# A change to a kernel

A Trainium2 kernel in raw Bass. Each change is traced through the code before it is run; then its result is given, and at the end why.

## The inputs

From the reference program:

~~~python
kernel_name = 'mk_sandwich_d1_jaxref_r4_68d77b'
~~~

The reference program's inputs, by name, type and shape:

~~~text
L0_attn_x: float32 [2, 4096, 256]
L0_attn_W_in: float32 [256, 1024]
L0_attn_conv_w: float32 [512, 1, 4]
L0_attn_conv_b: float32 [512]
L0_attn_W_xproj: float32 [512, 48]
L0_attn_W_dt: float32 [16, 512]
L0_attn_b_dt: float32 [512]
L0_attn_A_log: float32 [512, 16]
L0_attn_D_skip: float32 [512]
L0_attn_W_out: float32 [512, 256]
L0_ffn_router: float32 [256, 8]
L0_ffn_experts_gate: float32 [8, 256, 128]
L0_ffn_experts_up: float32 [8, 256, 128]
L0_ffn_experts_down: float32 [8, 128, 256]
L0_ffn_shared_gate: float32 [256, 256]
L0_ffn_shared_up: float32 [256, 256]
L0_ffn_shared_down: float32 [256, 256]
~~~

## The kernel

This version passes the check below. Parts that the changes do not touch are left out, as marked.

~~~python
from contextlib import ExitStack
import concourse.bass as bass
from concourse import mybir
class Stage:
    def __init__(self, sem, per):
        self.sem, self.per = sem, per
    def at(self, chunk, k=None):
        value = chunk * self.per + (self.per if k is None else k)
        return max(value, 0)
def mamba_moe_kernel(nc, x, w_in, conv_w, conv_b, w_xproj, w_dt, b_dt, a_log, d_skip, w_out,
                     router, e_gate, e_up, e_down, s_gate, s_up, s_down, out):
    f32 = mybir.dt.float32
    ALU, ACT, X = mybir.AluOpType, mybir.ActivationFunctionType, mybir.AxisListType.X
    P = 128
    BATCH, LENGTH, DM = x.shape
    DI, TAPS = conv_w.shape[0], conv_w.shape[2]
    NS = a_log.shape[1]
    RANK = w_dt.shape[0]
    E = router.shape[1]
    T = 512
    NT = T // P
    KM = DM // P
    J = DI // P
    SH = s_gate.shape[1] // P
    F = SH + E
    CHUNKS = BATCH * LENGTH // T
    EPS = 1e-5
    ROW_B, ROW_DT, ROW_C, ROW_K = 0, 32, 64, 96
    XD_ROWS = ROW_C + NS
    HTS = 2
    DAS = 2
    HS = 3
    with ExitStack() as ctx:
        def sb(name, shape, dt=f32):
            return ctx.enter_context(nc.sbuf_tensor(name, shape, dt))
        def ps(name):
            return ctx.enter_context(nc.psum_tensor(name, [P, 512], f32))
        def stage(name, per):
            return Stage(ctx.enter_context(nc.semaphore(name)), per)
        WIN = sb("w_in_sb", [P, KM, 2 * DI])
        WG = sb("w_gate_sb", [P, KM, F, P])
        WU = sb("w_up_sb", [P, KM, F, P])
        WD = sb("w_down_sb", [P, F, DM])
        WO = sb("w_out_sb", [P, J, DM])
        WX = sb("w_xproj_sb", [P, J, XD_ROWS])
        WDT = sb("w_dt_sb", [P, DI])
        WR = sb("router_sb", [P, KM, E])
        CW = sb("conv_w_sb", [P, J, TAPS])
        CB_ = sb("conv_b_sb", [P, J])
        BDT = sb("b_dt_sb", [P, J])
        DSK = sb("d_skip_sb", [P, J])
        ANEG = sb("a_neg", [P, J, NS])
        EPS4, HALF4, ONE = sb("eps", [P, NT]), sb("minus_half", [P, NT]), sb("one", [P, 1])
        MINUS4 = sb("minus_one", [P, NT])
        VE = {w: sb(f"var_eps_{w}", [P, NT]) for w in ("xa", "o", "x1", "y")}
        IDN = sb("ident", [P, P])
        RANKS = sb("ranks", [P, E])
        XA = sb("xa", [P, NT, DM])
        ZB = sb("z_buf", [P, J, T])
        XN = ZB[:, 0:2, :].rearrange("p j t -> p (j t)").rearrange("p (a d) -> p a d", a=NT)
        XT = ZB[:, 2:4, :]
        HALO = sb("halo", [P, BATCH, J, TAPS - 1])
        HEAD = sb("head", [P, J, TAPS - 1])
        HEAD1, HEAD2 = sb("head1", [P, J, 2]), sb("head2", [P, J, 1])
        U = sb("u", [P, 2, J, T])
        YD = sb("y_d", [P, J, T])
        SZ = sb("silu_z", [P, 2, J, T])
        DL = sb("delta", [P, 2, J, T])
        DU = sb("delta_u", [P, J, T])
        XD = sb("x_dbl", [P, 2, T])
        CT = sb("c_t", [P, 2, NT, NS])
        BB = sb("b_rows", [P, 2, T])
        BU = sb("d_bu", [P, 4, 2, T])
        H = sb("h", [P, HS, J, T])
        CARRY = sb("carry", [P, BATCH, NS, J])
        YT = sb("y_t", [P, NT, DI])
        XR = sb("xr", [P, NT, DM])
        X1T = sb("x1_t", [P, KM, T])
        TG = sb("silu_gate", [P, 2, T])
        HF = sb("hidden", [P, 2, T])
        UP = sb("up", [P, 2, T])
        CB = sb("coef_rows", [P, 2, T])
        ST = {w: sb(f"stats_{w}", [P, NT, 6]) for w in ("xa", "o")}
        ST["x1"] = ST["y"] = ST["o"]
        MV = {w: sb(f"mean_var_{w}", [P, NT, 2]) for w in ("xa", "o", "x1", "y")}
        RS = {w: sb(f"rstd_{w}", [P, NT]) for w in ("xa", "o", "x1", "y")}
        MR = {w: sb(f"mean_rstd_{w}", [P, NT]) for w in ("xa", "o", "x1", "y")}
        R_SMALL = sb("r_small", [P, 4, NT])
        RMAX, RSUM, RINV, R1 = (R_SMALL[:, i, :] for i in range(4))
        RM = sb("r_mask", [P, NT, E])
        COEF = sb("coef", [P, NT, E])
        B_ROWS = nc.dram_tensor("b_rows_hbm", [2, NS, T], f32).ap()
        K_ROWS = nc.dram_tensor("coef_rows_hbm", [2, E, T], f32).ap()
        HT = [ps(f"ht{i}") for i in range(HTS)]
        DN = [ps("dn0"), ps("dn1")]
        RP, RQ, RL = (DN[0][:, 64 + 32 * i:64 + 32 * i + NT * E].rearrange("p (a e) -> p a e", a=NT)
                      for i in range(3))
        DA = [ps(f"d_a{i}") for i in range(DAS)]
        RING = [ps("ring0"), ps("ring1")]
        const_ld, xa_ld = stage("const_ld", 0), stage("xa_ld", 16)
        xr_ld, out_st = stage("xr_ld", 16), stage("out_st", 16)
        bb_ld = [stage(f"bb{i}_ld", 16 * NS // 2) for i in range(2)]
        cb_ld = [stage(f"cb{i}_ld", 16 * E // 2) for i in range(2)]
        b_out, k_out = stage("b_out", 16), stage("k_out", 16)
        zeroed, ident_made, consts = stage("zeroed", 0), stage("ident_made", 0), stage("consts", 0)
        a_exp, ffn_ld = stage("a_exp", 0), stage("ffn_ld", 0)
        ht_full = stage("ht_full", NT * NS)
        full = {w: stage(f"{w}_full", n) for w, n in dict(
            yd=J, xt=KM, xin=J, z=J, x1t=KM, gt=F, up=F, cf=1, xd=1, ct=1, dl=J).items()}
        o_full, rt_full = stage("o_full", NT), stage("rt_full", NT)
        down = stage("down", F)
        ex = stage("ex", NS * J)
        yd, y_first, xt = stage("yd", J), stage("y_first", NT), stage("xt", KM)
        rstd = {w: stage(f"rstd_{w}_s", 2) for w in ("xa", "o", "x1", "y")}
        softplus = stage("softplus", J)
        halo = stage("halo_s", J)
        x1t, tg, up = stage("x1t_s", KM), stage("tg_s", F), stage("up_s", F)
        rex, cff = stage("rex", 1), stage("cff", 1)
        xd, ct = stage("xd_s", 1), stage("ct_s", 1)
        tap0 = stage("tap0", J)
        shift = {w: stage(f"shift_{w}", n) for w, n in dict(xa=2, o=1, x1=2, y=3).items()}
        stream = stage("stream", NT)
        scan, add_c, carry = stage("scan", NS * J), stage("add_c", (NS - 1) * NT), stage("carry_s", NS)
        stats = {w: stage(f"stats_{w}_s", 2 * NT) for w in ("xa", "o", "x1", "y")}
        norm = {w: stage(f"norm_{w}", NT) for w in ("xa", "x1")}
        resid = {w: stage(f"resid_{w}", NT) for w in ("o", "y")}
        y_gate = stage("y_gate", J)
        conv, u_s, sz = stage("conv", J * TAPS), stage("u_s", J), stage("sz", J)
        RT_STEPS = 18
        rt = stage("rt", RT_STEPS)
        bu = stage("bu", 2 * NS)
        hf = stage("hf", SH + 2 * E)
        du = stage("du", J)
        head = stage("head_s", 6)
        def hf_done(k):
            return k + 1 if k < SH else SH + 2 * (k + 1 - SH)
        def up_used(k):
            return k + 1 if k < SH else hf_done(k) - 1
        SLOTS = NS * NT
        XIN_PE, TAP0_ACT, CONV = (5, 5, 8, 9), (5, 6, 9, 10), (7, 8, 10, 12)
        YD_PE, YD_DVE, Y_GATE, OUT_PE = 3, 4, 5, (6, 6, 7, 7)
        X1_NORM, X1T_PE, ROUTER_PE, GATE_PE, PAIR = 11, 12, (13, 13, 14, 14), 15, 9
        ROUTE_DVE, ROUTE_EXP, XA_STATS = (16, 18, 19), 16, (28, 33, 37, 46)
        XD_PE, CF_PE, CT_PE = 20, 21, 47
        DL_PE, DL_ACT = (29, 30, 38, 39), (31, 31, 40, 40)
        DU_POOL = (58, 58, 60, 60)
        Z_PE = (57, 58, 60, 61)
        SILU = {9: [("u", 0), ("u", 1)], 14: [("u", 2), ("u", 3)], 59: [("z", 0), ("z", 1)], 62: [("z", 2), ("z", 3)]}
        def yd_bank(j):
            return RING[j] if j < 2 else DN[j - 2]
        def added(c, q):
            if q < NT:
                return y_first.sem, y_first.at(c, q + 1)
            return add_c.sem, add_c.at(c, q - NT + 1)
        def gate_slot(f):
            return GATE_PE + PAIR * (f // 2) + f % 2
        def silu_slot(f):
            return GATE_PE + PAIR * (f // 2) + 2
        def up_slot(f):
            return gate_slot(f) + 3
        def hf_slot(f):
            return gate_slot(f) + 5
        def down_slot(f):
            return gate_slot(f) + 8
        MIDDLE = ([("xd", 1, 0, 0), ("cf", -1, 0, 1)], [("dl", 1, 0, 0), ("dl", 1, 1, 1)],
                  [("dl", 1, 2, 0), ("dl", 1, 3, 1)], [("ct", 1, 0, 0)], [])
        RING_USE = [("xt", 1, 0, 0), ("xt", 1, 1, 1)]
        RING_USE += [("yd", -1, j, j) for j in range(2)] + [("xin", 1, j, j % 2) for j in range(J)]
        for pair in range(F // 2):
            RING_USE += [(what, -1, 2 * pair + i, i) for what in ("gt", "up") for i in range(2)] + MIDDLE[pair]
        RING_USE += [("z", 1, j, j % 2) for j in range(J)]
        ring_free = {"yd": (yd, 1), "xt": (xt, 1), "xin": (conv, TAPS), "z": (sz, 1),
                     "gt": (tg, 1), "up": (up, 1), "cf": (cff, 1), "xd": (xd, 1), "ct": (ct, 1),
                     "dl": (softplus, 1)}
        def ring_place(what, k):
            return next(i for i, use in enumerate(RING_USE) if use[0] == what and use[2] == k)
        def ring_bank(what, k):
            return RING[RING_USE[ring_place(what, k)][3]]
        def ring_user_before(s, lo, what, k):
            at = ring_place(what, k)
            back, bank = 0, RING_USE[at][3]
            while lo - back >= -2:
                at -= 1
                if at < 0:
                    at, back = len(RING_USE) - 1, back + 1
                before, part, kb, bank_before = RING_USE[at]
                if bank_before == bank and 0 <= lo - back + part < CHUNKS:
                    freed, per = ring_free[before]
                    return freed.sem, freed.at(s - back + part, per * (kb + 1))
            return xt.sem, 0
        def run(body):
            for s in range(-2, CHUNKS + 2):
                body(s, s, s % 2)
        def parts(lo):
            return exists(lo), exists(lo - 1), exists(lo + 1)
        def exists(chunk):
            return 0 <= chunk < CHUNKS
        def tokens(dram, batch, index):
            return dram[batch, bass.ds(index * T, T), :].rearrange("(a p) d -> p a d", p=P)
        block = ctx.enter_context(nc.Block())
        @block.sync
        def _(sp):
# ... lines 203 to 221 left out
            ffn_loads.append((WD[:, SH:F, :], e_down.rearrange("e p c -> p e c")))
            sp.dma_start(XA[:, :, :], tokens(x, 0, 0)).then_inc(xa_ld.sem, 16)
            with nc.allow_non_contiguous_dma(reason="512 values each"):
                for dst, src in loads:
# ... lines 226 to 235 left out
            def b_store(c, r):
                sp.wait_ge(xd.sem, xd.at(c))
                sp.dma_start(B_ROWS[r, :, :], XD[ROW_B:ROW_B + NS, r, :]).then_inc(b_out.sem, 16)
            def b_row(c, r, n):
                if n < 2:
                    if n == 0:
                        sp.wait_ge(b_out.sem, b_out.at(c))
                    sp.wait_ge(bu.sem, bu.at(c - 1, 2 * (n + NS - 2) + 2))
                else:
                    sp.wait_ge(bu.sem, bu.at(c, 2 * (n - 2) + 2))
                sp.dma_start(BB[:, n % 2, :], over_partitions(B_ROWS[r, n:n + 1, :]))\
                  .then_inc(bb_ld[n % 2].sem, 16)
            def coef_row(c, rc, e):
                if e == 0:
                    sp.wait_ge(cff.sem, cff.at(c))
                    sp.dma_start(K_ROWS[rc, :, :], XD[ROW_K:ROW_K + E, rc, :]).then_inc(k_out.sem, 16)
                    sp.wait_ge(k_out.sem, k_out.at(c))
                if e >= 2:
                    sp.wait_ge(hf.sem, hf.at(c, hf_done(SH + e - 2)))
                sp.dma_start(CB[:, e % 2, :], over_partitions(K_ROWS[rc, e:e + 1, :]))\
                  .then_inc(cb_ld[e % 2].sem, 16)
            def over_partitions(row):
                return row.unsqueeze(1).to_broadcast([1, P, T])
            def body(s, lo, r, half):
                with_scan, ffn, prep = parts(lo)
                for t in range(SLOTS):
# ... lines 262 to 267 left out
                    if lo + 2 > 0 and exists(lo + 2) and t == 2:
                        following, transposed = tokens(x, r, half + 1), full["xt"].at(s + 1)
                        sp.wait_ge(full["xt"].sem, transposed)
                        sp.dma_start(XA[:, :, :], following).then_inc(xa_ld.sem, 16)
                    if exists(lo - 2) and t == 3:
                        result, added = tokens(out, r, half - 1), stream.at(s - 2)
# ... lines 274 to 290 left out
        IDENT_MADE = 2 + E
        CONST_LOADS, FFN_LOADS = (7 + 3) * 16, (2 + 4 * KM + 2) * 16
        @block.tensor
        def _(pe):
# ... lines 295 to 297 left out
            def body(s, lo, r):
                with_scan, ffn, prep = parts(lo)
                if lo == 1:
                    pe.wait_ge(ffn_ld.sem, FFN_LOADS)
                for t in range(SLOTS):
                    if with_scan and t >= NT:
                        transpose_state(s, t - NT)
                    if ffn and t < NT // 2:
                        transpose_state(s - 1, SLOTS - NT + 2 * t)
                        transpose_state(s - 1, SLOTS - NT + 2 * t + 1)
                    if ffn:
                        ffn_part(s, lo, t)
                    if prep:
                        prep_part(s, lo, 1 - r, t)
            def x_t(s, lo):
                pe.wait_ge(norm["xa"].sem, norm["xa"].at(s + 1))
                for k in range(KM):
                    pe.wait_ge(*ring_user_before(s, lo, "xt", k))
                    for a in range(NT):
                        last = nc.tensor.transpose(ring_bank("xt", k)[:, a * P:(a + 1) * P],
                                                   XA[:, a, k * P:(k + 1) * P], IDN[:, :])
                    last.then_inc(full["xt"].sem, 1)
            def x_in(s, lo, j):
                if j == 0:
                    pe.wait_ge(xt.sem, xt.at(s + 1))
                pe.wait_ge(*ring_user_before(s, lo, "xin", j))
                for k in range(KM):
                    last = nc.tensor.matmul(ring_bank("xin", j)[:, :], WIN[:, k, j * P:(j + 1) * P],
                                            XT[:, k, :], start=(k == 0), stop=(k == KM - 1))
                last.then_inc(full["xin"].sem, 1)
            def transpose_state(c, q):
                n, a = q // NT, q % NT
                if a == 0:
                    pe.wait_ge(scan.sem, scan.at(c, (n + 1) * J))
                before, p = (c, q - HTS) if q >= HTS else (c - 1, q - HTS + SLOTS)
                pe.wait_ge(*added(before, p))
                for j in range(J):
                    last = nc.tensor.transpose(HT[q % HTS][:, j * P:(j + 1) * P],
                                               H[:, (NS * c + n) % HS, j, a * P:(a + 1) * P], IDN[:, :])
                last.then_inc(ht_full.sem, 1)
            def transpose_y(s, lo, j):
                pe.wait_ge(*added(s - 1, SLOTS - 1))
                if j < 2:
                    pe.wait_ge(*ring_user_before(s, lo, "yd", j))
                else:
                    pe.wait_ge(resid["y"].sem, resid["y"].at(s - 2))
                bank = yd_bank(j)
                for a in range(NT):
                    last = nc.tensor.transpose(bank[:, a * P:(a + 1) * P],
                                               YT[:, a, j * P:(j + 1) * P], IDN[:, :])
                last.then_inc(full["yd"].sem, 1)
            def project_out(c, a):
                for j in range(J):
                    last = nc.tensor.matmul(DN[a // 2][:, (a % 2) * DM:(a % 2 + 1) * DM],
                                            YD[:, j, a * P:(a + 1) * P], WO[:, j, :],
                                            start=(j == 0), stop=(j == J - 1))
                last.then_inc(o_full.sem, 1)
            def ffn_part(s, lo, t):
                c = s - 1
                if t == YD_PE:
                    for j in range(J):
                        transpose_y(s, lo, j)
                for a in range(NT):
                    if t == OUT_PE[a]:
                        pe.wait_ge(y_gate.sem, y_gate.at(c))
                        pe.wait_ge(resid["y"].sem, resid["y"].at(c - 1, 2 * (a // 2) + 2))
                        project_out(c, a)
                if t == X1T_PE:
                    for a in range(NT):
                        pe.wait_ge(norm["x1"].sem, norm["x1"].at(c, a + 1))
                        for k in range(KM):
                            last = nc.tensor.transpose(DN[k][:, a * P:(a + 1) * P],
                                                       XN[:, a, k * P:(k + 1) * P], IDN[:, :])
                            if a == NT - 1:
                                last.then_inc(full["x1t"].sem, 1)
                for a in range(NT):
                    if t == ROUTER_PE[a]:
                        pe.wait_ge(x1t.sem, x1t.at(c))
                        for k in range(KM):
                            last = nc.tensor.matmul(DN[0][:, a * E:(a + 1) * E],
                                                    X1T[:, k, a * P:(a + 1) * P], WR[:, k, :],
                                                    start=(k == 0), stop=(k == KM - 1))
                        last.then_inc(rt_full.sem, 1)
                for f in range(F):
                    if t == gate_slot(f):
                        pe.wait_ge(*ring_user_before(s, lo, "gt", f))
                        bank = ring_bank("gt", f)
                        for k in range(KM):
                            last = nc.tensor.matmul(bank[:, :], WG[:, k, f, :], X1T[:, k, :],
                                                    start=(k == 0), stop=(k == KM - 1))
                        last.then_inc(full["gt"].sem, 1)
                    if t == up_slot(f):
                        pe.wait_ge(*ring_user_before(s, lo, "up", f))
                        bank = ring_bank("up", f)
                        for k in range(KM):
                            last = nc.tensor.matmul(bank[:, :], WU[:, k, f, :], X1T[:, k, :],
                                                    start=(k == 0), stop=(k == KM - 1))
                        last.then_inc(full["up"].sem, 1)
                    if t == down_slot(f):
                        down_part(c, f)
                if t == CF_PE:
                    pe.wait_ge(rt.sem, rt.at(c))
                    pe.wait_ge(*ring_user_before(s, lo, "cf", 0))
                    bank = ring_bank("cf", 0)
                    for a in range(NT):
                        last = nc.tensor.matmul(bank[0:E, a * P:(a + 1) * P], COEF[:, a, :],
                                                IDN[:, :], start=True, stop=True)
                    last.then_inc(full["cf"].sem, 1)
            def down_part(c, f):
                pe.wait_ge(hf.sem, hf.at(c, hf_done(f)))
                if f == 0:
                    pe.wait_ge(rt.sem, rt.at(c))
                for a in range(NT):
                    last = nc.tensor.matmul(DN[a // 2][:, (a % 2) * DM:(a % 2 + 1) * DM],
                                            HF[:, f % 2, a * P:(a + 1) * P], WD[:, f, :],
                                            start=(f == 0 and a % 2 == 0), stop=(f == F - 1),
                                            skip_group_check=True)
                last.then_inc(down.sem, 1)
            def prep_part(s, lo, o, t):
                c = s + 1
                if t == 0:
                    x_t(s, lo)
                for j in range(J):
                    if t == XIN_PE[j]:
                        x_in(s, lo, j)
                for j in range(J):
                    if t == Z_PE[j]:
                        pe.wait_ge(*ring_user_before(s, lo, "z", j))
                        for k in range(KM):
                            last = nc.tensor.matmul(ring_bank("z", j)[:, :], WIN[:, k, DI + j * P:DI + (j + 1) * P],
                                                    XT[:, k, :], start=(k == 0), stop=(k == KM - 1))
                        last.then_inc(full["z"].sem, 1)
                if t == XD_PE:
                    pe.wait_ge(*ring_user_before(s, lo, "xd", 0))
                    for j in range(J):
                        pe.wait_ge(u_s.sem, u_s.at(c, j + 1))
                        last = nc.tensor.matmul(ring_bank("xd", 0)[0:XD_ROWS, :], WX[:, j, :], U[:, o, j, :],
                                                start=(j == 0), stop=(j == J - 1))
                    last.then_inc(full["xd"].sem, 1)
                for j in range(J):
                    if t == DL_PE[j]:
                        if j == 0:
                            pe.wait_ge(xd.sem, xd.at(c))
                        pe.wait_ge(*ring_user_before(s, lo, "dl", j))
                        nc.tensor.matmul(ring_bank("dl", j)[:, :],
                                         WDT[ROW_DT:ROW_DT + RANK, j * P:(j + 1) * P],
                                         XD[ROW_DT:ROW_DT + RANK, o, :], start=True, stop=True)\
                          .then_inc(full["dl"].sem, 1)
                if t == CT_PE:
                    pe.wait_ge(xd.sem, xd.at(c))
                    pe.wait_ge(*ring_user_before(s, lo, "ct", 0))
                    for a in range(NT):
                        last = nc.tensor.matmul(ring_bank("ct", 0)[:, a * NS:(a + 1) * NS],
                                                XD[ROW_C:ROW_C + NS, o, a * P:(a + 1) * P],
                                                IDN[ROW_C:ROW_C + NS, ROW_C:ROW_C + NS],
                                                start=True, stop=True)
                    last.then_inc(full["ct"].sem, 1)
            run(body)
        @block.scalar
        def _(act):
# ... lines 458 to 460 left out
            def decay(s, r, i):
                n, j = i // J, i % J
                if i < DAS:
                    act.wait_ge(scan.sem, scan.at(s - 1, NS * J - DAS + i + 1))
                else:
                    act.wait_ge(scan.sem, scan.at(s, i - DAS + 1))
                if n == 0:
                    act.wait_ge(softplus.sem, softplus.at(s, j + 1))
                nc.scalar.activation(DA[i % DAS][:, :], DL[:, r, j, :], ACT.Exp,
                                     scale=ANEG[:, j, n:n + 1]).then_inc(ex.sem, 1)
            def first_state(s, r, a):
                act.wait_ge(ht_full.sem, ht_full.at(s, a + 1))
                act.wait_ge(ct.sem, ct.at(s))
                act.wait_ge(full["yd"].sem, full["yd"].at(s - 1))
                nc.scalar.activation(YT[:, a, :], HT[a % HTS][:, :], ACT.Copy, scale=CT[:, r, a, 0:1])\
                  .then_inc(y_first.sem, 1)
            def normed(w, c, dst, src):
                act.wait_ge(shift[w].sem, shift[w].at(c))
                if w == "x1":
                    act.wait_ge(resid["o"].sem, resid["o"].at(c))
                for a in range(NT):
                    nc.scalar.activation(dst[:, a, :], src[:, a, :], ACT.Identity,
                                         bias=MR[w][:, a:a + 1], scale=RS[w][:, a:a + 1])\
                      .then_inc(norm[w].sem, 1)
            def shift_result(c):
                act.wait_ge(shift["y"].sem, shift["y"].at(c))
                for a in range(NT):
                    act.wait_ge(resid["y"].sem, resid["y"].at(c, a + 1))
                    nc.scalar.activation(XR[:, a, :], XR[:, a, :], ACT.Identity,
                                         bias=MR["y"][:, a:a + 1]).then_inc(stream.sem, 1)
            def body(s, lo, r):
                with_scan, ffn, prep = parts(lo)
                o = 1 - r
                for t in range(SLOTS):
                    ahead = t + DAS
                    if with_scan and ahead < SLOTS:
                        decay(s, r, ahead)
                    if prep and ahead >= SLOTS:
                        decay(s + 1, o, ahead - SLOTS)
                    if with_scan and NT < t <= 2 * NT:
                        first_state(s, r, t - NT - 1)
                    if exists(lo - 2) and t == 3:
                        shift_result(s - 2)
                    if ffn:
                        ffn_part(s, lo, o, t)
                    if prep:
                        prep_part(s, lo, o, t)
                    if exists(lo + 2) and t == 55:
                        normed("xa", s + 2, XA, XA)
            def ffn_part(s, lo, o, t):
                c = s - 1
                if t == X1_NORM:
                    normed("x1", c, XN, XR)
                if t == X1T_PE:
                    for k in range(KM):
                        act.wait_ge(full["x1t"].sem, full["x1t"].at(c, k + 1))
                        act.wait_ge(full["up"].sem, full["up"].at(c - 1))
                        nc.scalar.activation(X1T[:, k, :], DN[k][:, :], ACT.Copy)\
                          .then_inc(x1t.sem, 1)
                if t == ROUTE_EXP:
                    act.wait_ge(rt.sem, rt.at(c, 2))
                    nc.scalar.activation(RP[:, :, :], RP[:, :, :], ACT.Exp).then_inc(rex.sem, 1)
                for f in range(F):
                    if t == silu_slot(f):
                        act.wait_ge(full["gt"].sem, full["gt"].at(c, f + 1))
                        act.wait_ge(hf.sem, hf.at(c, up_used(f - 2)) if f >= 2 else hf.at(c - 1, up_used(F + f - 2)))
                        nc.scalar.activation(TG[:, f % 2, :], ring_bank("gt", f)[:, :], ACT.Silu)\
                          .then_inc(tg.sem, 1)
                    if t == up_slot(f) + 1:
                        act.wait_ge(full["up"].sem, full["up"].at(c, f + 1))
                        nc.scalar.activation(UP[:, f % 2, :], ring_bank("up", f)[:, :], ACT.Copy)\
                          .then_inc(up.sem, 1)
                if t == CF_PE + 1:
                    act.wait_ge(full["cf"].sem, full["cf"].at(c))
                    nc.scalar.activation(XD[ROW_K:ROW_K + E, o, :], ring_bank("cf", 0)[0:E, :],
                                         ACT.Copy).then_inc(cff.sem, 1)
            def prep_part(s, lo, o, t):
                c = s + 1
                if t == 1:
                    for k in range(KM):
                        act.wait_ge(full["xt"].sem, full["xt"].at(c, k + 1))
                        nc.scalar.activation(XT[:, k, :], ring_bank("xt", k)[:, :], ACT.Copy)\
                          .then_inc(xt.sem, 1)
                for j in range(J):
                    if t == TAP0_ACT[j]:
                        act.wait_ge(full["xin"].sem, full["xin"].at(c, j + 1))
                        act.wait_ge(head.sem, head.at(c))
                        nc.scalar.activation(HALO[:, o, j, :], ring_bank("xin", j)[:, T - TAPS + 1:], ACT.Copy)\
                          .then_inc(halo.sem, 1)
                        act.wait_ge(yd.sem, yd.at(c - 2))
                        act.wait_ge(du.sem, du.at(c - 2))
                        nc.scalar.activation(U[:, o, j, TAPS - 1:], ring_bank("xin", j)[:, TAPS - 1:], ACT.Identity,
                                             bias=CB_[:, j:j + 1], scale=CW[:, j, TAPS - 1:])\
                          .then_inc(tap0.sem, 1)
                for what, k in SILU.get(t, ()):
                    if what == "u":
                        act.wait_ge(conv.sem, conv.at(c, TAPS * (k + 1)))
                        nc.scalar.activation(U[:, o, k, :], U[:, o, k, :], ACT.Silu).then_inc(u_s.sem, 1)
                    else:
                        act.wait_ge(full["z"].sem, full["z"].at(c, k + 1))
                        act.wait_ge(y_gate.sem, y_gate.at(s - 1))
                        nc.scalar.activation(SZ[:, o, k, :], ring_bank("z", k)[:, :], ACT.Silu).then_inc(sz.sem, 1)
                if t == XD_PE + 1:
                    act.wait_ge(full["xd"].sem, full["xd"].at(c))
                    act.wait_ge(b_out.sem, b_out.at(c - 2))
                    nc.scalar.activation(XD[0:XD_ROWS, o, :], ring_bank("xd", 0)[0:XD_ROWS, :], ACT.Copy)\
                      .then_inc(xd.sem, 1)
                for j in range(J):
                    if t == DL_ACT[j]:
                        act.wait_ge(full["dl"].sem, full["dl"].at(c, j + 1))
                        act.wait_ge(du.sem, du.at(c - 2))
                        nc.scalar.activation(DL[:, o, j, :], ring_bank("dl", j)[:, :], ACT.Softplus,
                                             bias=BDT[:, j:j + 1]).then_inc(softplus.sem, 1)
                if t == CT_PE + 1:
                    act.wait_ge(full["ct"].sem, full["ct"].at(c))
                    act.wait_ge(add_c.sem, add_c.at(c - 2))
                    nc.scalar.activation(CT[:, o, :, :].rearrange("p a n -> p (a n)"),
                                         ring_bank("ct", 0)[:, 0:NT * NS], ACT.Copy).then_inc(ct.sem, 1)
            run(body)
        @block.vector
        def _(dve):
# ... lines 582 to 587 left out
            nc.vector.memset(EPS4[:, :], EPS).then_inc(zeroed.sem, 1)
            dve.wait_ge(const_ld.sem, CONST_LOADS)
            dve.wait_ge(ident_made.sem, IDENT_MADE)
            dve.wait_ge(a_exp.sem, 1)
            nc.vector.tensor_scalar(ANEG[:, :, :], ANEG[:, :, :], -1.0, None, ALU.mult).then_inc(consts.sem, 1)
            dve.wait_ge(consts.sem, 1)
            def scan_step(s, r, n, j):
                dve.wait_ge(ex.sem, ex.at(s, n * J + j + 1))
                if j % 2 == 0:
                    dve.wait_ge(bu.sem, bu.at(s, 2 * n + j // 2 + 1))
                if j == 0:
                    dve.wait_ge(ht_full.sem, ht_full.at(s, NT * (n - HS + 1)))
                    dve.wait_ge(carry.sem, carry.at(s, n - HS + 1))
                nc.vector.tensor_tensor_scan(H[:, (NS * s + n) % HS, j, :], DA[(n * J + j) % DAS][:, :],
                                             BU[:, (2 * n + j // 2) % 4, j % 2, :],
                                             CARRY[:, r, n, j:j + 1], ALU.mult, ALU.add)\
                  .then_inc(scan.sem, 1)
            def add_state(c, r, q):
                n, a = q // NT, q % NT
                dve.wait_ge(ht_full.sem, ht_full.at(c, q + 1))
                dve.wait_ge(*added(c, q - NT))
                nc.vector.scalar_tensor_tensor(YT[:, a, :], HT[q % HTS][:, :], CT[:, r, a, n:n + 1],
                                               YT[:, a, :], ALU.mult, ALU.add).then_inc(add_c.sem, 1)
            def skip_u(c, o, j):
                dve.wait_ge(full["yd"].sem, full["yd"].at(c, j + 1))
                dve.wait_ge(o_full.sem, o_full.at(c - 1))
                nc.vector.scalar_tensor_tensor(YD[:, j, :], U[:, o, j, :], DSK[:, j:j + 1], yd_bank(j)[:, :],
                                               ALU.mult, ALU.add).then_inc(yd.sem, 1)
            def moments(w, c, a, tile):
                nc.vector.bn_stats(ST[w][:, a, :], tile).then_inc(stats[w].sem, 1)
            def moments_end(w, c):
                dve.wait_ge(stats[w].sem, stats[w].at(c, NT))
                dve.wait_ge(shift[w].sem, shift[w].at(c - 1))
                for a in range(NT):
                    nc.vector.bn_aggr(MV[w][:, a, :], ST[w][:, a, :]).then_inc(stats[w].sem, 1)
            def add_stream_o(c, a):
                dve.wait_ge(xr_ld.sem, xr_ld.at(c))
                dve.wait_ge(rstd["o"].sem, rstd["o"].at(c))
                nc.vector.scalar_tensor_tensor(XR[:, a, :], dn(a), RS["o"][:, a:a + 1], XR[:, a, :],
                                               ALU.mult, ALU.add).then_inc(resid["o"].sem, 1)
            def add_stream_y(c, a):
                dve.wait_ge(rstd["y"].sem, rstd["y"].at(c))
                nc.vector.scalar_tensor_tensor(XR[:, a, :], dn(a), RS["y"][:, a:a + 1], XR[:, a, :],
                                               ALU.mult, ALU.add).then_inc(resid["y"].sem, 1)
            def dn(a):
                return DN[a // 2][:, (a % 2) * DM:(a % 2 + 1) * DM]
            def body(s, lo, r):
                with_scan, ffn, prep = parts(lo)
                o = 1 - r
                for t in range(SLOTS):
                    if with_scan:
                        scan_step(s, r, t // J, t % J)
                    if ffn:
                        ffn_part(s - 1, o, t)
                    if prep:
                        conv_part(s + 1, o, t)
                    if with_scan and t > 2 * NT:
                        add_state(s, r, t - NT - 1)
                    if exists(lo + 2) and t in XA_STATS:
                        a = XA_STATS.index(t)
                        dve.wait_ge(xa_ld.sem, xa_ld.at(s + 2))
                        moments("xa", s + 2, a, XA[:, a, :])
                        if a == NT - 1:
                            moments_end("xa", s + 2)
                    if ffn and t == 0:
                        add_state(s - 1, o, SLOTS - NT - 1)
                    if exists(lo - 2) and t == 0:
                        for a in range(NT):
                            add_stream_y(s - 2, a)
                    if ffn and t in (1, 2):
                        for a in (2 * t - 2, 2 * t - 1):
                            add_state(s - 1, o, SLOTS - NT + a)
            def over(t):
                return t.unsqueeze(2).to_broadcast([P, NT, E])
            def route(c, i):
                if i == 2:
                    dve.wait_ge(rex.sem, rex.at(c))
                elif i > 0:
                    dve.wait_ge(rt.sem, rt.at(c, i))
                logits = DN[0][:, 0:NT * E].rearrange("p (a e) -> p a e", a=NT)
                if i == 0:
                    dve.wait_ge(rt_full.sem, rt_full.at(c))
                    last = nc.vector.tensor_reduce(RMAX, logits, X, ALU.max)
                elif i == 1:
# ... lines 672 to 691 left out
                elif i == 10:
                    last = nc.vector.scalar_tensor_tensor(RL[:, :, :], RM[:, :, :], -4.0, RP[:, :, :],
                                                          ALU.mult, ALU.add)
                elif i == 16:
                    last = nc.vector.tensor_tensor(RM[:, :, :], RM[:, :, :], RQ[:, :, :], ALU.add)
                else:
                    last = nc.vector.tensor_tensor(COEF[:, :, :], RM[:, :, :], RP[:, :, :], ALU.mult)
                last.then_inc(rt.sem, 1)
            def ffn_part(c, o, t):
                if t == YD_DVE:
                    for j in range(J):
                        skip_u(c, o, j)
                if t in (9, 10):
                    a = 2 * t - 18
                    dve.wait_ge(o_full.sem, o_full.at(c, a + 2))
                    moments("o", c, a, dn(a))
                    moments("o", c, a + 1, dn(a + 1))
                    if a == 2:
                        moments_end("o", c)
                if t == 11:
                    for a in range(NT):
                        add_stream_o(c, a)
                    for a in range(NT):
                        dve.wait_ge(resid["o"].sem, resid["o"].at(c, a + 1))
                        moments("x1", c, a, XR[:, a, :])
                    moments_end("x1", c)
                if t == ROUTE_DVE[0]:
                    route(c, 0)
                    route(c, 1)
                for half in range(2):
                    if t == ROUTE_DVE[1 + half]:
                        for i in range(8):
                            route(c, 8 * half + 2 + i)
                if t == 61:
                    dve.wait_ge(down.sem, down.at(c))
                    for a in range(NT):
                        moments("y", c, a, dn(a))
                    moments_end("y", c)
            def conv_part(c, o, t):
                for j in range(J):
                    for i in range(TAPS - 1):
                        if t != CONV[j]:
                            continue
                        bank = ring_bank("xin", j)
                        if i == 0:
                            dve.wait_ge(tap0.sem, tap0.at(c, j + 1))
                            dve.wait_ge(head.sem, head.at(c))
                            nc.vector.scalar_tensor_tensor(U[:, o, j, 0:TAPS - 1], bank[:, 0:TAPS - 1],
                                                           CW[:, j, TAPS - 1:], HEAD[:, j, :],
                                                           ALU.mult, ALU.add).then_inc(conv.sem, 1)
                        k = TAPS - 2 - i
                        back = TAPS - 1 - k
                        dve.wait_ge(conv.sem, conv.at(c, TAPS * j + i + 1))
                        nc.vector.scalar_tensor_tensor(U[:, o, j, back:], bank[:, 0:T - back], CW[:, j, k:k + 1],
                                                       U[:, o, j, back:], ALU.mult, ALU.add)\
                          .then_inc(conv.sem, 1)
            run(body)
        @block.gpsimd
        def _(pool):
# ... lines 751 to 759 left out
            def before_chunk(c, o):
                def taps(k, width):
                    return CW[:, :, k:k + 1].to_broadcast([P, J, width])
                pool.wait_ge(halo.sem, halo.at(c - 2))
                pool.wait_ge(conv.sem, conv.at(c - 1))
# ... lines 765 to 779 left out
            def rstd_of(w, c):
                used = (norm if w in norm else resid)[w]
                pool.wait_ge(stats[w].sem, stats[w].at(c))
                pool.wait_ge(used.sem, used.at(c - 1))
                nc.gpsimd.tensor_tensor(VE[w][:, :], MV[w][:, :, 1], EPS4[:, :], ALU.add)\
                  .then_inc(rstd[w].sem, 1)
                pool.wait_ge(rstd[w].sem, rstd[w].at(c, 1))
                nc.gpsimd.tensor_tensor(RS[w][:, :], VE[w][:, :], HALF4[:, :], ALU.pow)\
                  .then_inc(rstd[w].sem, 1)
                if w == "y":
                    pool.wait_ge(stream.sem, stream.at(c - 1))
                pool.wait_ge(rstd[w].sem, rstd[w].at(c))
                if w == "o":
                    pool.wait_ge(shift["y"].sem, shift["y"].at(c - 1))
                nc.gpsimd.tensor_tensor(MR[w][:, :], MV[w][:, :, 0], RS[w][:, :], ALU.mult)\
                  .then_inc(shift[w].sem, 1)
                if w == "y":
                    pool.wait_ge(shift["y"].sem, shift["y"].at(c, 1))
                    pool.wait_ge(shift["o"].sem, shift["o"].at(c))
                    nc.gpsimd.tensor_tensor(MR["y"][:, :], MR["y"][:, :], MR["o"][:, :], ALU.add)\
                      .then_inc(shift["y"].sem, 1)
                if w != "o":
                    pool.wait_ge(shift[w].sem, shift[w].at(c, 2 if w == "y" else 1))
                    nc.gpsimd.tensor_tensor(MR[w][:, :], MR[w][:, :], MINUS4[:, :], ALU.mult)\
                      .then_inc(shift[w].sem, 1)
            def inflow(s, n, h):
                pool.wait_ge(bb_ld[n % 2].sem, bb_ld[n % 2].at(s, 16 * (n // 2 + 1)))
                if n == 0:
                    pool.wait_ge(du.sem, du.at(s, 2 * h + 2))
                if n < 2:
                    pool.wait_ge(scan.sem, scan.at(s - 1, (n + NS - 2) * J + 2 * h + 2))
                else:
                    pool.wait_ge(scan.sem, scan.at(s, (n - 2) * J + 2 * h + 2))
                nc.gpsimd.tensor_tensor(BU[:, (2 * n + h) % 4, :, :], DU[:, 2 * h:2 * h + 2, :],
                                        BB[:, n % 2, :].unsqueeze(1).to_broadcast([P, 2, T]),
                                        ALU.mult).then_inc(bu.sem, 1)
            def body(s, lo, r):
                with_scan, ffn, prep = parts(lo)
                o = 1 - r
                for t in range(SLOTS):
                    n = t // NT
                    if t == 0 and ffn:
                        keep_state(s - 1, o, NS - 1)
                    if t > 0 and t % NT == 0 and with_scan:
                        keep_state(s, r, n - 1)
                    if with_scan and n + 1 < NS and t % 2 == 0:
                        inflow(s, n + 1, t % NT // 2)
                    if ffn and t == 60:
                        rstd_of("y", s - 1)
                    if ffn and t == Y_GATE:
                        for j in range(J):
                            gate_y(s - 1, o, j)
                    if ffn and t == 10:
                        rstd_of("o", s - 1)
                    if ffn and t == 11:
                        rstd_of("x1", s - 1)
                    if exists(lo + 2) and t == 50:
                        rstd_of("xa", s + 2)
                    for f in range(F):
                        if ffn and t == hf_slot(f):
                            hidden(s - 1, f)
                    if prep and t == 1:
                        before_chunk(s + 1, o)
                    if prep:
                        prep_part(s + 1, s, o, t)
            def keep_state(c, r, n):
                pool.wait_ge(scan.sem, scan.at(c, (n + 1) * J))
                nc.gpsimd.tensor_tensor(CARRY[:, r, n, :], H[:, (NS * c + n) % HS, :, T - 1],
                                        ONE[:, 0:1].to_broadcast([P, J]), ALU.mult).then_inc(carry.sem, 1)
            def gate_y(c, o, j):
                pool.wait_ge(yd.sem, yd.at(c, j + 1))
                pool.wait_ge(sz.sem, sz.at(c))
                nc.gpsimd.tensor_tensor(YD[:, j, :], YD[:, j, :], SZ[:, o, j, :], ALU.mult).then_inc(y_gate.sem, 1)
            def hidden(c, f):
                pool.wait_ge(tg.sem, tg.at(c, f + 1))
                pool.wait_ge(up.sem, up.at(c, f + 1))
                pool.wait_ge(down.sem, down.at(c, f - 1))
                nc.gpsimd.tensor_tensor(HF[:, f % 2, :], TG[:, f % 2, :], UP[:, f % 2, :], ALU.mult).then_inc(hf.sem, 1)
                if f >= SH:
                    pool.wait_ge(hf.sem, hf.at(c, hf_done(f) - 1))
                    e = f - SH
                    pool.wait_ge(cb_ld[e % 2].sem, cb_ld[e % 2].at(c, 16 * (e // 2 + 1)))
                    nc.gpsimd.tensor_tensor(HF[:, f % 2, :], HF[:, f % 2, :], CB[:, e % 2, :], ALU.mult)\
                      .then_inc(hf.sem, 1)
            def prep_part(c, s, o, t):
                for j in range(J):
                    if t == DU_POOL[j]:
                        pool.wait_ge(softplus.sem, softplus.at(c, j + 1))
                        pool.wait_ge(u_s.sem, u_s.at(c, j + 1))
                        pool.wait_ge(bu.sem, bu.at(s, 2 * NS - 1 + j // 2))
                        nc.gpsimd.tensor_tensor(DU[:, j, :], DL[:, o, j, :], U[:, o, j, :], ALU.mult)\
                          .then_inc(du.sem, 1)
                if t in (59, 62):
                    inflow(c, 0, (t - 59) // 3)
            run(body)
_INS = ["L0_attn_x", "L0_attn_W_in", "L0_attn_conv_w", "L0_attn_conv_b", "L0_attn_W_xproj",
# ... lines 876 to 878 left out
def kernel(**inputs):
# ... lines 880 to 885 left out
    for name in _INS:
        a = _np.ascontiguousarray(inputs[name])
        arrays[name + "_in"] = a
        args.append(nc.dram_tensor(name + "_in", a.shape, _mybir.dt.from_np(a.dtype),
                                   kind="ExternalInput").ap())
    shape = inputs["L0_attn_x"].shape
    args.append(nc.dram_tensor("out", shape, _mybir.dt.float32, kind="ExternalOutput").ap())
    mamba_moe_kernel(nc, *args)
    r = _run(nc, [arrays], core_ids=[0])
    return r.results[0]["out"]
~~~

## The check

Each version is built for the chip and then run in the instruction-level simulator with its race detector on. The run must end, and the outputs must be finite and agree with the reference within bounds. A version can fail by a data race, a semaphore race, a deadlock, NaN or inf, wrong values, a read of memory that it has not written, or a refusal by the build. The simulator fills memory that was never written with NaN and refuses most reads of bytes that still belong to an earlier tile. The race detector takes semaphore waits and drains, with what follows from them, as order. Queue order serves between TensorE's matmuls and transposes, except in the row-tile case below; on another engine it does not order a compute instruction's write after an earlier compute instruction's read, whatever the distance. It also counts as data races, when nothing orders them, two engines on one PSUM bank and 32-partition quadrant, reads included; two matmuls from different row tiles of one tiling mode into one bank and quadrant; and two Pool instructions in which different Q7 cores both read or both write the same 16 partitions, the cores being counted from each operand's start partition. A wait on an engine's compute instruction covers its earlier compute instructions. Most reads of SBUF or PSUM bytes last written under another tensor's name are refused, padding included.

## Change 1, to the kernel above

~~~diff
--- before.py
+++ after.py
@@ -107,7 +107,7 @@
         ht_full = stage("ht_full", NT * NS)
         full = {w: stage(f"{w}_full", n) for w, n in dict(
             yd=J, xt=KM, xin=J, z=J, x1t=KM, gt=F, up=F, cf=1, xd=1, ct=1, dl=J).items()}
-        o_full, rt_full = stage("o_full", NT), stage("rt_full", NT)
+        o_full, rt_full = stage("o_full", NT), stage("rt_full", 1)
         down = stage("down", F)
         ex = stage("ex", NS * J)
         yd, y_first, xt = stage("yd", J), stage("y_first", NT), stage("xt", KM)
@@ -137,15 +137,17 @@
         def up_used(k):
             return k + 1 if k < SH else hf_done(k) - 1
         SLOTS = NS * NT
-        XIN_PE, TAP0_ACT, CONV = (5, 5, 8, 9), (5, 6, 9, 10), (7, 8, 10, 12)
+        XIN_PE, TAP0_ACT, CONV = (5, 5, 8, 9), (5, 6, 9, 10), (7, 8, 11, 12)
         YD_PE, YD_DVE, Y_GATE, OUT_PE = 3, 4, 5, (6, 6, 7, 7)
-        X1_NORM, X1T_PE, ROUTER_PE, GATE_PE, PAIR = 11, 12, (13, 13, 14, 14), 15, 9
-        ROUTE_DVE, ROUTE_EXP, XA_STATS = (16, 18, 19), 16, (28, 33, 37, 46)
-        XD_PE, CF_PE, CT_PE = 20, 21, 47
-        DL_PE, DL_ACT = (29, 30, 38, 39), (31, 31, 40, 40)
+        O_STATS, X1_STATS, X1T_PE = 9, 10, 11
+        PAIR_AT = (12, 21, 31, 41, 51)
+        ROUTER_PE, ROUTE_DVE, ROUTE_EXP = 14, (15, 17, 18), 15
+        XD_PE, CF_PE, CT_PE = 18, 20, 47
+        DL_PE, DL_ACT = (27, 28, 37, 38), (29, 29, 39, 39)
+        XA_STATS, XA_RSTD, XA_NORM = (31, 31, 41, 41), 43, 49
         DU_POOL = (58, 58, 60, 60)
         Z_PE = (57, 58, 60, 61)
-        SILU = {9: [("u", 0), ("u", 1)], 14: [("u", 2), ("u", 3)], 59: [("z", 0), ("z", 1)], 62: [("z", 2), ("z", 3)]}
+        SILU = {8: [("u", 0), ("u", 1)], 12: [("u", 2), ("u", 3)], 59: [("z", 0), ("z", 1)], 62: [("z", 2), ("z", 3)]}
         def yd_bank(j):
             return RING[j] if j < 2 else DN[j - 2]
         def added(c, q):
@@ -153,14 +155,16 @@
                 return y_first.sem, y_first.at(c, q + 1)
             return add_c.sem, add_c.at(c, q - NT + 1)
         def gate_slot(f):
-            return GATE_PE + PAIR * (f // 2) + f % 2
+            return PAIR_AT[f // 2] + f % 2
         def silu_slot(f):
-            return GATE_PE + PAIR * (f // 2) + 2
+            return PAIR_AT[f // 2] + 2
         def up_slot(f):
             return gate_slot(f) + 3
         def hf_slot(f):
             return gate_slot(f) + 5
         def down_slot(f):
+            if f // 2 + 1 < len(PAIR_AT):
+                return PAIR_AT[f // 2 + 1] + (2, 5)[f % 2]
             return gate_slot(f) + 8
         MIDDLE = ([("xd", 1, 0, 0), ("cf", -1, 0, 1)], [("dl", 1, 0, 0), ("dl", 1, 1, 1)],
                   [("dl", 1, 2, 0), ("dl", 1, 3, 1)], [("ct", 1, 0, 0)], [])
@@ -346,22 +350,26 @@
                     last = nc.tensor.transpose(bank[:, a * P:(a + 1) * P],
                                                YT[:, a, j * P:(j + 1) * P], IDN[:, :])
                 last.then_inc(full["yd"].sem, 1)
-            def project_out(c, a):
-                for j in range(J):
+            def project_out(c, j):
+                pe.wait_ge(y_gate.sem, y_gate.at(c, j + 1))
+                if j == 0:
+                    pe.wait_ge(yd.sem, yd.at(c))
+                    pe.wait_ge(resid["y"].sem, resid["y"].at(c - 1))
+                for a in range(NT):
                     last = nc.tensor.matmul(DN[a // 2][:, (a % 2) * DM:(a % 2 + 1) * DM],
                                             YD[:, j, a * P:(a + 1) * P], WO[:, j, :],
-                                            start=(j == 0), stop=(j == J - 1))
-                last.then_inc(o_full.sem, 1)
+                                            start=(j == 0 and a % 2 == 0), stop=(j == J - 1),
+                                            skip_group_check=True)
+                    if j == J - 1:
+                        last.then_inc(o_full.sem, 1)
             def ffn_part(s, lo, t):
                 c = s - 1
                 if t == YD_PE:
                     for j in range(J):
                         transpose_y(s, lo, j)
-                for a in range(NT):
-                    if t == OUT_PE[a]:
-                        pe.wait_ge(y_gate.sem, y_gate.at(c))
-                        pe.wait_ge(resid["y"].sem, resid["y"].at(c - 1, 2 * (a // 2) + 2))
-                        project_out(c, a)
+                for j in range(J):
+                    if t == OUT_PE[j]:
+                        project_out(c, j)
                 if t == X1T_PE:
                     for a in range(NT):
                         pe.wait_ge(norm["x1"].sem, norm["x1"].at(c, a + 1))
@@ -370,16 +378,18 @@
                                                        XN[:, a, k * P:(k + 1) * P], IDN[:, :])
                             if a == NT - 1:
                                 last.then_inc(full["x1t"].sem, 1)
-                for a in range(NT):
-                    if t == ROUTER_PE[a]:
-                        pe.wait_ge(x1t.sem, x1t.at(c))
+                if t == ROUTER_PE:
+                    pe.wait_ge(x1t.sem, x1t.at(c))
+                    for a in range(NT):
                         for k in range(KM):
                             last = nc.tensor.matmul(DN[0][:, a * E:(a + 1) * E],
                                                     X1T[:, k, a * P:(a + 1) * P], WR[:, k, :],
                                                     start=(k == 0), stop=(k == KM - 1))
-                        last.then_inc(rt_full.sem, 1)
+                    last.then_inc(rt_full.sem, 1)
                 for f in range(F):
                     if t == gate_slot(f):
+                        if f == 0:
+                            pe.wait_ge(x1t.sem, x1t.at(c))
                         pe.wait_ge(*ring_user_before(s, lo, "gt", f))
                         bank = ring_bank("gt", f)
                         for k in range(KM):
@@ -505,11 +515,11 @@
                         ffn_part(s, lo, o, t)
                     if prep:
                         prep_part(s, lo, o, t)
-                    if exists(lo + 2) and t == 55:
+                    if exists(lo + 2) and t == XA_NORM:
                         normed("xa", s + 2, XA, XA)
             def ffn_part(s, lo, o, t):
                 c = s - 1
-                if t == X1_NORM:
+                if t == X1_STATS:
                     normed("x1", c, XN, XR)
                 if t == X1T_PE:
                     for k in range(KM):
@@ -643,12 +653,12 @@
                         conv_part(s + 1, o, t)
                     if with_scan and t > 2 * NT:
                         add_state(s, r, t - NT - 1)
-                    if exists(lo + 2) and t in XA_STATS:
-                        a = XA_STATS.index(t)
-                        dve.wait_ge(xa_ld.sem, xa_ld.at(s + 2))
-                        moments("xa", s + 2, a, XA[:, a, :])
-                        if a == NT - 1:
-                            moments_end("xa", s + 2)
+                    for a in range(NT):
+                        if exists(lo + 2) and t == XA_STATS[a]:
+                            dve.wait_ge(xa_ld.sem, xa_ld.at(s + 2))
+                            moments("xa", s + 2, a, XA[:, a, :])
+                            if a == NT - 1:
+                                moments_end("xa", s + 2)
                     if ffn and t == 0:
                         add_state(s - 1, o, SLOTS - NT - 1)
                     if exists(lo - 2) and t == 0:
@@ -701,14 +711,12 @@
                 if t == YD_DVE:
                     for j in range(J):
                         skip_u(c, o, j)
-                if t in (9, 10):
-                    a = 2 * t - 18
-                    dve.wait_ge(o_full.sem, o_full.at(c, a + 2))
-                    moments("o", c, a, dn(a))
-                    moments("o", c, a + 1, dn(a + 1))
-                    if a == 2:
-                        moments_end("o", c)
-                if t == 11:
+                if t == O_STATS:
+                    for a in range(NT):
+                        dve.wait_ge(o_full.sem, o_full.at(c, 2 * (a // 2) + 2))
+                        moments("o", c, a, dn(a))
+                    moments_end("o", c)
+                if t == X1_STATS:
                     for a in range(NT):
                         add_stream_o(c, a)
                     for a in range(NT):
@@ -829,11 +837,11 @@
                     if ffn and t == Y_GATE:
                         for j in range(J):
                             gate_y(s - 1, o, j)
-                    if ffn and t == 10:
+                    if ffn and t == O_STATS:
                         rstd_of("o", s - 1)
-                    if ffn and t == 11:
+                    if ffn and t == X1_STATS:
                         rstd_of("x1", s - 1)
-                    if exists(lo + 2) and t == 50:
+                    if exists(lo + 2) and t == XA_RSTD:
                         rstd_of("xa", s + 2)
                     for f in range(F):
                         if ffn and t == hf_slot(f):
~~~

### Trace

1. The hunks in order.
- `rt_full` goes from NT to 1 per chunk.
- The slot tables change: CONV, the new O_STATS=9, X1_STATS=10, X1T_PE=11, PAIR_AT, ROUTER_PE, ROUTE_DVE, ROUTE_EXP, XD_PE, CF_PE, DL_PE, DL_ACT, XA_* and SILU.
- `down_slot` is now tied to the next pair's start.
- `project_out` loops with j outside and a inside, over DN[0] and DN[1].
- The router runs in one slot with one increment.
- Gate f=0 gains an x1t wait.
- ACT, DVE and Pool blocks for xa, o and x1 move to the new slots.

Sizes from the code: NT=4, J=4 and KM=2 (tuples and XN's view). F=10 from five MIDDLE entries. With RP spaced 32 columns and ROW_K rows, E=8 and SH=2 fit. SLOTS=64.

2. `project_out` accumulation. `start=(j == 0 and a % 2 == 0)`: at j=0, a=0 starts DN[0], a=1 does not, a=2 starts DN[1], a=3 does not. Is a=1 added onto stale bits left by the yd transposes? The Trainium skill's PSUM page says a first_mm clears the bits of the whole 2 KiB bank on the quadrants written, and the output covers 128 partitions. So a=1 at j=0 overwrites, and j=1..3 add. No later start falls in either bank within the group, so all four sums are whole.

3. DN ownership before that. yd banks 2 and 3 are DN[0] and DN[1], read by `skip_u`. At j=0 `pe.wait_ge(yd.sem, yd.at(c))` covers all four reads. The previous y residual reads of DN are covered by `resid["y"].at(c - 1)`, now the whole chunk. YD[:, j] is written by DVE, then multiplied in place by Pool, and `y_gate.at(c, j + 1)` covers that j and earlier ones. Overwriting YD in the next chunk waits `o_full.at(c - 1)`. The fourth increment is on j=3, a=3, the last matmul of all, and matmuls complete in order.

4. o_full values. Increments come at j=3 for a=0,1,2,3. DVE waits 2 for a=0,1 and 4 for a=2,3. At value 2, PE may still write a=2,3 in DN[1] while DVE reads DN[0]. Could that be a bank conflict? The banks differ, and nothing more goes into DN[0] before X1T, which waits norm x1, behind all of resid o.

5. Shared ST: "o", "x1" and "y" use one buffer. Does an x1 bn_stats write overtake an o bn_aggr read? `add_stream_o` waits rstd o, whose Pool side waits `stats["o"].at(c)` = 8 per chunk, the aggregates included. The o stats of the next chunk follow o_full, which follows resid y, rstd y and stats y. Ordered.

6. Router. Each a runs k=0,1 to its end before the next start, so a cleared bit harms no open group. One increment on the last matmul meets `rt_full.at(c)` = c+1 in `route` i=0. DN[0] was last read by ACT's X1T copies, and x1t is waited. Gates at 12 and 13 now run before the router at 14; the wait at f=0 orders X1T for gate 0, and gate 1 follows on the same queue.

7. Ring order on PE against RING_USE. The slots are xt 0, yd 3, xin 5,5,8,9, gt 12,13, up 15,16, xd 18, cf 20, gt 21,22, up 24,25, dl 27,28, gt 31,32, up 34,35, dl 37,38, gt 41,42, up 44,45, ct 47, gt 51,52, up 54,55, z 57,58,60,61. That is the list's order, so `ring_user_before` names the real predecessor. gt0 waits conv of xin2 (DVE 11), gt1 conv of xin3 (DVE 12), xd waits up0 (ACT 16), cf waits up1 (ACT 17), gt2 waits xd (ACT 19), gt3 waits cff (ACT 21), and gt4 and gt6 wait softplus (ACT 29, 39).

8. Is there a cycle in slots 8 to 12? ACT 8 SiLU of u0,u1 waits DVE 7 and 8, which need tap0 from ACT 5 and 6. DVE 9 needs o_full from PE 7, which needs Pool 5. Pool 9 needs DVE 9. DVE 10 needs Pool 9. Pool 10 needs DVE 10, and its inflow comes first. ACT 10 normed x1 needs Pool 10, then does tap0 of j=3. DVE 11 conv j=2 needs ACT 9, and DVE 12 conv j=3 needs ACT 10. ACT 12 SiLU u2,u3 needs DVE 12. The scan at DVE 10 needs the exp from ACT 8 and bu from Pool 6. `add_state` q=5 at DVE 10 needs PE 9, whose y_first comes from ACT 8 and whose xin3 waits DVE 8. No wait points forward.

9. Slots 14 to 26: router PE 14, DVE 15, ACT exp 15, DVE 17 and 18, then `rt` for PE 20 and for down 0 at 23. PE 14's state transpose q=10 needs add q=8 from DVE 13. Closed.

10. Down and HF. Down slots are 23,26,33,36,43,46,53,56,59,60. Hidden slots are 17,18,26,27,36,37,46,47,56,57. hidden(2) waits down 0 (PE 23), hidden(3) waits down 1 (PE 26), hidden(8) waits down 6 (PE 53), hidden(9) waits down 7 (PE 56). In turn down 1 needs hidden(1) (Pool 18), and down 7 needs hidden(7) (Pool 47). DVE 61 waits all of down, ended at PE 60. TG and UP reuse: silu 2 at ACT 23 waits hidden 0 (Pool 17), silu 4 at 33 waits hidden 2 (Pool 26), and the UP copies follow on ACT behind those waits. down 0's start in DN[0] follows `rt.at(c)`, so the router scratch is dead by then.

11. xa. Statistics a=0,1 at 31 and a=2,3 at 41 each wait xa_ld, issued at SP slot 2. `moments_end` runs once at a=3. Pool 43 waits stats, and ACT 49 waits shift xa before overwriting XA. ST reuse is ordered through xa_ld, full xt and norm xa of the chunk before. U, DL and XD writes keep their waits (`yd.at(c-2)`, `du.at(c-2)`, `b_out.at(c-2)`).

12. The SP slot placing of `b_row` and `coef_row` is left out. Pool now asks for coefficient row 0 at slot 26, after inflow(7,1), which allows b rows through n=9. cff comes at ACT 21. The printed lines show no stall. Uses of `GATE_PE`, `PAIR` or `X1_NORM` in left-out lines cannot be checked; every printed use has been replaced.

13. Forecast: no printed line yields a race, a cycle or a wrong sum. The riskiest new access is the interleaved accumulation of a=0,1 in one DN bank, closed by the single start per bank plus `yd.at(c)` and `resid["y"].at(c - 1)`. The remaining doubt is the unseen SP slots. A pass is expected.

Verdict before the run: it passes the check (chance of passing: 88 in 100).

### Result

The version passed the check.

## Why change 1 passed

A near version failed with a data race:

~~~text
PsumBankConflict: PSUM bank conflict (core 0): DVE READ(dn0) and the earlier PE WRITE(dn0) both use PSUM bank 2, partitions 0-31, and nothing orders them: the earlier instruction is PE instruction #386 and engine DVE is only synchronized with PE instructions through #385.
Prior Instruction I-1547 :  PE Matmult out=[dt.float32@dn0_set+256:[[512, 128], [1, 256]]] in=[dt.float32@w_out_sb_set+768:[[1024, 128], [1, 256]], dt.float32@y_d_set+1664:[[2048, 128], [1, 128]]] start_tensor_calc=False stop_tensor_calc=True tile_size=(128, 128) tile_position=(0, 0)  update:S[o_full]++1
[cut]
~~~

From that version to this one:

~~~diff
--- before.py
+++ after.py
@@ -714,5 +714,5 @@
                 if t == O_STATS:
                     for a in range(NT):
-                        dve.wait_ge(o_full.sem, o_full.at(c, a + 1))
+                        dve.wait_ge(o_full.sem, o_full.at(c, 2 * (a // 2) + 2))
                         moments("o", c, a, dn(a))
                     moments_end("o", c)
~~~

The riskiest spot is the o statistics. `project_out` now runs j outside and a inside, so at j=3 the four `o_full` increments come from a=0,1,2,3, and a=0 and a=1 share DN[0]. DVE may read `dn(0)` only once a=1 has also written.

The near version waits `o_full.at(c, a + 1)`. For a=0 that needs one increment of the chunk. The message shows the result: DVE reads dn0 synchronised only through PE #385, while #386 writes `dn0_set+256`. Its operands `w_out_sb_set+768` and `y_d_set+1664` (3*512 + 128) are j=3, a=1, with `S[o_full]++1`.

This version waits `2 * (a // 2) + 2`: 2 for a=0,1 and 4 for a=2,3, the last increment of each bank. At 2, PE may still write DN[1] while DVE reads DN[0], which are different banks.

The deciding rule is in the check's text and the message: two engines on one PSUM bank and quadrant need an order, disjoint columns included. The PSUM skill page agrees for the chip. Before the change, the wait `at(c, a + 2)` with a=0 and 2 gave the same values, over one group per a.

The sums survive interleaving because `start=(j == 0 and a % 2 == 0)` clears each bank once (PSUM page).

The trace in hindsight. The forecast was right. Step 4 decided it: it recounted `o_full` as 2 for DN[0] and 4 for DN[1], which is what the near version lacked. Step 13 called the interleaved accumulation the riskiest access, and step 2 closed that by the single start per bank. Step 1 fitted E=8 and SH=2 as a guess, and step 12 rests on it; step 10 needs only F=10. Step 12 rests on left-out SP slots, and its doubt about a stall and about unseen uses of removed names is settled for the simulator by the pass; no chip run was made.

To carry over. When a matmul loop is reordered so that several outputs in one PSUM bank finish together, check that each reader's semaphore value covers the last write into that whole bank, not only into its own columns.
